# A change to a kernel

A Trainium2 kernel in Tile. Each change is traced through the code before it is run; then its result is given, and at the end why.

## The inputs

From the reference program:

~~~python
kernel_name = 'mk_flamingo_gated_d2_seqx_r4_206e28'
~~~

The reference program's inputs, by name, type and shape:

~~~text
x: float32 [8, 256, 256]
ctx_1024: float32 [8, 256, 256]
mask_1x1xSxS2_ik0: int32 [1, 1, 256, 256]
mask_1x1xSxS2_if1: int32 [1, 1, 256, 256]
mask_BxS2_bf1: bool [8, 256]
g_xattn: float32 [2]
g_ffn: float32 [2]
L0_xattn_m1_wq: float32 [256, 256]
L0_xattn_m1_bq: float32 [256]
L0_xattn_m1_wk: float32 [256, 256]
L0_xattn_m1_bk: float32 [256]
L0_xattn_m1_wv: float32 [256, 256]
L0_xattn_m1_bv: float32 [256]
L0_xattn_m1_wo: float32 [256, 256]
L0_xattn_m1_bo: float32 [256]
L0_xattn_ln1_g: float32 [256]
L0_xattn_ln1_b: float32 [256]
L0_xattn_m2_wq: float32 [256, 256]
L0_xattn_m2_bq: float32 [256]
L0_xattn_m2_wk: float32 [256, 256]
L0_xattn_m2_bk: float32 [256]
L0_xattn_m2_wv: float32 [256, 256]
L0_xattn_m2_bv: float32 [256]
L0_xattn_m2_wo: float32 [256, 256]
L0_xattn_m2_bo: float32 [256]
L0_xattn_ln2_g: float32 [256]
L0_xattn_ln2_b: float32 [256]
L0_xattn_ff_w1: float32 [256, 1024]
L0_xattn_ff_b1: float32 [1024]
L0_xattn_ff_w2: float32 [1024, 256]
L0_xattn_ff_b2: float32 [256]
L0_xattn_ln3_g: float32 [256]
L0_xattn_ln3_b: float32 [256]
L0_ffn_W1: float32 [8, 256, 1024]
L0_ffn_b1: float32 [8, 1024]
L0_ffn_W2: float32 [8, 1024, 256]
L0_ffn_b2: float32 [8, 256]
L0_ffn_Wg: float32 [256, 8]
L0_ffn_bg: float32 [8]
L1_xattn_Wq: float32 [256, 256]
L1_xattn_bq: float32 [256]
L1_xattn_Wkv: float32 [256, 512]
L1_xattn_bkv: float32 [512]
L1_xattn_Wo: float32 [256, 256]
L1_xattn_bo: float32 [256]
L1_ffn_router_W: float32 [256, 8]
L1_ffn_router_b: float32 [8]
L1_ffn_W1: float32 [8, 256, 1024]
L1_ffn_b1: float32 [8, 1024]
L1_ffn_W2: float32 [8, 1024, 256]
L1_ffn_b2: float32 [8, 256]
~~~

## The kernel

This version passes the check below. Lines that stand in the diff are not repeated here, as marked.

~~~python
# ... lines 1 to 10 stand in the diff
PSUM = bass.MemoryType.PSUM
P = 128
B, S, D = 8, 256, 256
# ... lines 14 to 19 stand in the diff
BIG = 3e38
ROWS = [
    "L0_xattn_m1_bv", "L0_xattn_m1_bo", "L0_xattn_ln1_g", "L0_xattn_ln1_b",
    "L0_xattn_m2_bv", "L0_xattn_m2_bo", "L0_xattn_ln2_g", "L0_xattn_ln2_b",
    "L0_xattn_ff_b2", "L0_xattn_ln3_g", "L0_xattn_ln3_b",
    "L1_xattn_bq", "L1_xattn_bo",
# ... lines 26 to 37 stand in the diff
        nc.sync.dma_start(out=t, in_=a["x"][b].rearrange("(t p) d -> p t d", p=P))
        x_sb.append(t)
    ident = const.tile([P, P], F32, tag="ident", name="ident")
    make_identity(nc, ident)
    mhalf = const.tile([P, 2], F32, tag="mhalf", name="mhalf")
    nc.gpsimd.memset(mhalf, -0.5)
    shp = const.tile([P, 2 + 32 + NE], F32, tag="shp", name="shp")
    nc.sync.dma_start(out=shp, in_=a["shape_consts"])
    m_par = (shp[:, 0:1], shp[:, 1:2])
    cos = shp[:, 2:18].rearrange("p (t f) -> p t f", t=2)
    sin = shp[:, 18:34].rearrange("p (t f) -> p t f", t=2)
    rev = shp[:, 34 : 34 + NE]
    cols_in = const.tile([16, P], F32, tag="cols_in", name="cols_in")
    nc.sync.dma_start(out=cols_in, in_=a["cols"])
    rows = const.tile([P, len(ROWS), D], F32, tag="rows", name="rows")
    nc.sync.dma_start(out=rows, in_=a["rows"].partition_broadcast(P))
    row = {n: rows[:, i, :] for i, n in enumerate(ROWS)}
    bkv = const.tile([P, 2 * D], F32, tag="bkv", name="bkv")
    nc.sync.dma_start(out=bkv, in_=a["L1_xattn_bkv"].partition_broadcast(P))
    bg = [const.tile([P, NE], F32, tag=f"bg{i}", name=f"bg{i}") for i in range(2)]
    nc.sync.dma_start(out=bg[0], in_=a["L0_ffn_bg"].partition_broadcast(P))
    nc.sync.dma_start(out=bg[1], in_=a["L1_ffn_router_b"].partition_broadcast(P))
    def load_w(pool, name, n_out):
        k = a[name].shape[0] // P
        w = pool.tile([P, k, n_out], F32, tag=name, name=name)
        nc.sync.dma_start(out=w, in_=a[name].rearrange("(k p) n -> p k n", p=P))
        return w
    g_in = const.tile([P, 4], F32, tag="g_in", name="g_in")
    nc.sync.dma_start(out=g_in[:, 0:2], in_=a["g_xattn"].partition_broadcast(P))
    nc.sync.dma_start(out=g_in[:, 2:4], in_=a["g_ffn"].partition_broadcast(P))
# ... lines 68 to 76 stand in the diff
        mk = pool.tile(shape, F32, tag="mk" + tag, name="mk" + tag)
        nc.vector.tensor_scalar(mk, raw, 0.0, None, ALU.not_equal)
# ... lines 79 to 99 stand in the diff
        any_k = sp.tile([P, B], F32, tag="any_k", name="any_k")
# ... lines 101 to 112 stand in the diff
            self.work, self.small, self.psum = work, small, psum
        def mm_psum(self, name):
            return self.psum.tile([P, 2, D], F32, tag="mm", name=name, bufs=2)
        def layernorm(self, dst, src):
            st = self.small.tile([P, 2, 6], F32, tag="ln_st", name="ln_st")
            mv = self.small.tile([P, 2, 2], F32, tag="ln_mv", name="ln_mv")
            ve = self.small.tile([P, 2], F32, tag="ln_ve", name="ln_ve")
            rs = self.small.tile([P, 2], F32, tag="ln_rs", name="ln_rs")
            for t in range(2):
                nc.vector.bn_stats(st[:, t, :], src[:, t, :])
                nc.vector.bn_aggr(mv[:, t, :], st[:, t, :])
            nc.vector.tensor_scalar(ve, mv[:, :, 1], EPS, None, ALU.add)
            nc.gpsimd.tensor_tensor(rs, ve, mhalf, ALU.pow)
            for t in range(2):
                nc.vector.tensor_scalar(
                    dst[:, t, :], src[:, t, :], mv[:, t, 0:1], rs[:, t : t + 1], ALU.subtract, ALU.mult
                )
        def transpose_ps(self, src, name):
            ps = self.mm_psum(name)
            for k in range(2):
                for t in range(2):
                    nc.tensor.transpose(ps[:, k, t * P : (t + 1) * P], src[:, t, k * P : (k + 1) * P], ident)
            return ps
        def transpose(self, dst, src):
            nc.scalar.copy(dst, self.transpose_ps(src, "tr_ps"))
        def transposed(self, src, tag):
            dst = self.work.tile([P, 2, S], F32, tag=tag, name=tag)
            self.transpose(dst, src)
            return dst
        def proj_T(self, w, xT):
            ps = self.mm_psum("projT_ps")
            for o in range(2):
                for k in range(2):
                    nc.tensor.matmul(
                        ps[:, o, :], w[:, k, o * P : (o + 1) * P], xT[:, k, :], start=(k == 0), stop=(k == 1)
                    )
            return ps
        def proj(self, xT, w, cs=slice(0, D)):
            ps = self.mm_psum("proj_ps")
            n = xT.shape[1]
            for t in range(2):
                for k in range(n):
                    nc.tensor.matmul(
                        ps[:, t, :], xT[:, k, t * P : (t + 1) * P], w[:, k, cs], start=(k == 0), stop=(k == n - 1)
                    )
            return ps
        def keys(self, ps, bias=None):
            kT = [self.work.tile([P, 2, S], F32, tag=f"kT{j}", name=f"kT{j}") for j in range(2)]
            for j in range(2):
                for o in range(2):
                    if bias is None:
                        nc.vector.tensor_scalar(kT[j][:, o, :], ps[:, o, :], m_par[j], None, ALU.mult)
                    else:
                        nc.vector.tensor_scalar(
                            kT[j][:, o, :], ps[:, o, :], bias[:, o : o + 1], m_par[j], ALU.add, ALU.mult
                        )
            return kT
        def add_row(self, dst, src, r):
            nc.vector.tensor_tensor(dst, src, r.unsqueeze(1).to_broadcast([P, 2, D]), ALU.add)
        def heads(self, qT, kT, v, cap, scale, fix=None):
            o_sb = self.work.tile([P, 2, D], F32, tag="o_sb", name="o_sb")
            for t in range(2):
                o_ps = self.psum.tile([P, H, HD], F32, tag="o", name="o_ps", bufs=1)
                sums = self.small.tile([P, H], F32, tag="sums", name="sums")
                for i in range(H // 2):
                    c, r = i // 4, 32 * (i % 4)
                    s_ps = self.psum.tile([P, 2, S], F32, tag="s", name="s_ps", bufs=3)
                    for j in range(2):
                        nc.tensor.matmul(
                            s_ps[:, j, :],
                            qT[r : r + 32, c, t * P : (t + 1) * P],
                            kT[j][r : r + 32, c, :],
                            start=True,
                            stop=True,
                        )
                    sm = self.work.tile([P, 2, S], F32, tag="sm", name="sm", bufs=3)
                    nc.vector.tensor_tensor(sm, s_ps, cap[:, t : t + 1, :].to_broadcast([P, 2, S]), ALU.min)
                    nm = self.small.tile([P, 2], F32, tag="nm", name="nm")
                    nc.vector.tensor_reduce(nm, sm, AX.X, ALU.max, negate=True)
                    if scale != 1.0:
                        nms = self.small.tile([P, 2], F32, tag="nms", name="nms")
                        nc.vector.tensor_scalar(nms, nm, scale, None, ALU.mult)
                        nm = nms
                    p = self.work.tile([P, 2, S], F32, tag="p", name="p", bufs=3)
                    for j in range(2):
                        h = 2 * i + j
                        nc.scalar.activation(
                            p[:, j, :], sm[:, j, :], AF.Exp, bias=nm[:, j : j + 1], scale=scale,
                            accum_out=sums[:, h : h + 1],
                        )
                    pt_ps = self.psum.tile([P, 2, 2, P], F32, tag="pt", name="pt_ps", bufs=2)
                    for j in range(2):
                        for k in range(2):
                            nc.tensor.transpose(pt_ps[:, j, k, :], p[:, j, k * P : (k + 1) * P], ident)
                    pt = self.work.tile([P, 2, 2, P], F32, tag="pt", name="pt", bufs=3)
                    if i % 4 == 3:
                        nc.vector.tensor_copy(pt, pt_ps)
                    else:
                        nc.scalar.copy(pt, pt_ps)
                    for j in range(2):
                        h = 2 * i + j
                        for k in range(2):
                            nc.tensor.matmul(
                                o_ps[:, h, :], pt[:, j, k, :], v[:, k, h * HD : (h + 1) * HD],
                                start=(k == 0), stop=(k == 1),
                            )
                rec = self.small.tile([P, H], F32, tag="rec", name="rec")
                nc.vector.reciprocal(rec, sums)
                if fix is not None:
                    recf = self.small.tile([P, H], F32, tag="recf", name="recf")
                    nc.vector.tensor_scalar(recf, rec, fix, None, ALU.mult)
                    rec = recf
                nc.vector.tensor_tensor(
                    o_sb[:, t, :].rearrange("p (h d) -> p h d", h=H),
                    o_ps,
                    rec.unsqueeze(2).to_broadcast([P, H, HD]),
# ... lines 229 to 242 stand in the diff
                return self.small.tile([P, 2, n] if n > 1 else [P, 2], F32, tag=tag, name=tag)
            def all_e(x):
                return x.unsqueeze(2).to_broadcast(shape)
            V = nc.vector
            V.tensor_tensor(lg, ps[:, :, 0:NE], bg[layer].unsqueeze(1).to_broadcast(shape), ALU.add)
            mx, den, rden = sm("mx", 1), sm("den", 1), sm("rden", 1)
            V.tensor_reduce(mx, lg, AX.X, ALU.max)
            V.tensor_tensor(lg, lg, all_e(mx), ALU.subtract)
            ex, pr = sm("ex"), sm("pr")
            nc.scalar.activation(ex, lg, AF.Exp)
            V.tensor_reduce(den, ex, AX.X, ALU.add)
            V.reciprocal(rden, den)
            V.tensor_tensor(pr, ex, all_e(rden), ALU.mult)
            def top(p, n):
                m, key, km, oh = sm(f"m{n}", 1), sm(f"key{n}"), sm(f"km{n}", 1), sm(f"oh{n}")
                V.tensor_reduce(m, p, AX.X, ALU.max)
                V.tensor_tensor(key, p, all_e(m), ALU.is_equal)
                V.tensor_tensor(key, key, rev.unsqueeze(1).to_broadcast(shape), ALU.mult)
# ... lines 261 to 339 stand in the diff
        k = Blocks(work, small, psum)
        w = {n: load_w(w0, n, D) for n in WEIGHTS}
        ff1 = load_w(w0, "L0_xattn_ff_w1", FF)
        ff2 = load_w(w0, "L0_xattn_ff_w2", D)
        for b in range(B):
            at = slice(b * S, (b + 1) * S)
            nc.sync.dma_start(out=ctxT[:, :, at], in_=a["ctxT"][:, at].rearrange("(k p) t -> p k t", p=P))
        def wt(tag):
            return work.tile([P, 2, D], F32, tag=tag, name=tag)
        def mha(m, q_in_T, kv_T, cap):
            pre = f"L0_xattn_{m}_"
            qT = wt("qT")
            cq, ck = COLS[pre + "bq"], COLS[pre + "bk"]
            ps = k.proj_T(w[pre + "wq"], q_in_T)
            for o in range(2):
                nc.scalar.activation(qT[:, o, :], ps[:, o, :], AF.Identity, bias=cols[:, cq + o : cq + o + 1])
            kT = k.keys(k.proj_T(w[pre + "wk"], kv_T), cols[:, ck : ck + 2])
            v = wt("v")
            k.add_row(v, k.proj(kv_T, w[pre + "wv"]), row[pre + "bv"])
            oT = k.heads(qT, kT, v, cap, 1.0)
            return k.proj(oT, w[pre + "wo"]), row[pre + "bo"]
        def add_norm(tag, xin, ps, bias, n):
            r, y = wt("r"), wt(tag)
            k.add_row(r, ps, bias)
            nc.gpsimd.tensor_tensor(r, r, xin, ALU.add)
            z = wt("z")
            k.layernorm(z, r)
            for t in range(2):
                nc.gpsimd.tensor_tensor(z[:, t, :], z[:, t, :], row[f"L0_xattn_ln{n}_g"], ALU.mult)
                nc.gpsimd.tensor_tensor(y[:, t, :], z[:, t, :], row[f"L0_xattn_ln{n}_b"], ALU.add)
            return y
        for b in range(B):
            at = slice(b * S, (b + 1) * S)
            x0 = wt("x0")
            k.layernorm(x0, x_sb[b])
            x0T = k.transposed(x0, "xT")
            x2 = add_norm("x2", x0, *mha("m1", x0T, x0T, cap_self), 1)
            x2T = k.transposed(x2, "xT")
            x4 = add_norm("x4", x2, *mha("m2", x2T, ctxT[:, :, at], cap_src), 2)
            x4T = k.transposed(x4, "xT")
            hT = work.tile([P, NF, S], F32, tag="ffh", name="ffh")
            for f in range(NF):
                if f % 2 == 0:
                    ps = k.mm_psum("ff_ps")
                for c in range(2):
                    nc.tensor.matmul(
                        ps[:, f % 2, :], ff1[:, c, f * P : (f + 1) * P], x4T[:, c, :], start=(c == 0), stop=(c == 1)
                    )
                cb = COLS["L0_xattn_ff_b1"] + f
                nc.scalar.activation(hT[:, f, :], ps[:, f % 2, :], AF.Relu, bias=cols[:, cb : cb + 1])
# ... lines 390 to 396 stand in the diff
        k = Blocks(work, small, psum)
        wq = load_w(w1, "L1_xattn_Wq", D)
        wkv = load_w(w1, "L1_xattn_Wkv", 2 * D)
        wo = load_w(w1, "L1_xattn_Wo", D)
        def wt(tag):
            return work.tile([P, 2, D], F32, tag=tag, name=tag)
        def rotated(src, tag, eng):
            dst = wt(tag)
            sv = src.rearrange("p t (h f i) -> p t h f i", h=H, i=2)
            dv = dst.rearrange("p t (h f i) -> p t h f i", h=H, i=2)
            tmp = [work.tile([P, H, HD // 2], F32, tag=f"{tag}{j}", name=f"{tag}{j}") for j in range(2)]
            for t in range(2):
                c, s = (z[:, t : t + 1, :].to_broadcast([P, H, HD // 2]) for z in (cos, sin))
                te, to = sv[:, t, :, :, 0], sv[:, t, :, :, 1]
                for j, (x, y, op) in enumerate(((c, s, ALU.subtract), (s, c, ALU.add))):
                    eng.tensor_tensor(tmp[0], te, x, ALU.mult)
                    eng.tensor_tensor(tmp[1], to, y, ALU.mult)
                    eng.tensor_tensor(dv[:, t, :, :, j], tmp[0], tmp[1], op)
            return dst
        for b in range(B):
            at = slice(b * S, (b + 1) * S)
            cT = ctxT[:, :, at]
            kb, v = wt("kb"), wt("v")
            k.add_row(kb, k.proj(cT, wkv, slice(0, D)), bkv[:, 0:D])
            k.add_row(v, k.proj(cT, wkv, slice(D, 2 * D)), bkv[:, D : 2 * D])
            kT = k.keys(k.transpose_ps(rotated(kb, "kr", nc.gpsimd), "kT_ps"))
            xn = wt("xn")
            k.layernorm(xn, x_sb[b])
            xT = k.transposed(xn, "xT")
            qb = wt("qb")
            k.add_row(qb, k.proj(xT, wq), row["L1_xattn_bq"])
            qT = k.transposed(rotated(qb, "qr", nc.vector), "qT")
            cap = cap_ctx[:, b : b + 1, :].to_broadcast([P, 2, S])
            oT = k.heads(qT, kT, v, cap, 64**-0.5, nanfix[:, b : b + 1])
            r = wt("r")
# ... lines 432 to 438 stand in the diff
    f = np.float32
    odd = (np.arange(P) // HD) % 2
    inv_freq = (f(1.0) / np.power(f(10000.0), np.arange(0, HD, 2, dtype=f) / f(HD))).astype(f)
    pos = f(10.0) * (np.arange(S, dtype=f) / f(S))
# ... lines 443 to 448 stand in the diff
    from concourse.bass_utils import run_bass_kernel_spmd
# ... lines 450 to 455 stand in the diff
    }
    for n, v in given.items():
        if n not in ROWS and n not in COLS and n != "ctx_1024":
            arrays[n] = np.ascontiguousarray(v.view(np.uint8) if v.dtype == np.bool_ else v)
    nc = bacc.Bacc("TRN2", target_bir_lowering=False, num_devices=1)
    args = {
        n: nc.dram_tensor(f"in_{n}", v.shape, mybir.dt.from_np(v.dtype), kind="ExternalInput").ap()
        for n, v in arrays.items()
    }
    out = nc.dram_tensor("out_x", (B, S, D), F32, kind="ExternalOutput").ap()
    with tile.TileContext(nc) as tc:
        flamingo_kernel(tc, args, out)
    r = run_bass_kernel_spmd(nc, [{f"in_{n}": v for n, v in arrays.items()}], core_ids=[0])
    return r.results[0]["out_x"]
~~~

## The check

Each version is built for the chip and then run in the instruction-level simulator with its race detector on. The run must end, and the outputs must be finite and agree with the reference within bounds. A version can fail by a data race, a semaphore race, a deadlock, NaN or inf, wrong values, a read of memory that it has not written, or a refusal by the build. The simulator fills memory that was never written with NaN and refuses most reads of bytes that still belong to an earlier tile. Tile gives a tile its slot at its first write; tiles of one tag take their slots in the order in which the code first writes them, while other ready work may be reordered; a deadlock over slots is found when the kernel is built. The race detector takes semaphore waits and drains, with what follows from them, as order. Queue order serves between TensorE's matmuls and transposes, except in the row-tile case below; on another engine it does not order a compute instruction's write after an earlier compute instruction's read, whatever the distance. It also counts as data races, when nothing orders them, two engines on one PSUM bank and 32-partition quadrant, reads included; two matmuls from different row tiles of one tiling mode into one bank and quadrant; and two Pool instructions in which different Q7 cores both read or both write the same 16 partitions, the cores being counted from each operand's start partition. A wait on an engine's compute instruction covers its earlier compute instructions. Most reads of SBUF or PSUM bytes last written under another tensor's name are refused, padding included.

## Change 1, to the kernel above

~~~diff
--- before.py
+++ after.py
@@ -1,10 +1,13 @@
 from contextlib import ExitStack
 import concourse.bass as bass
 import concourse.tile as tile
-from concourse import mybir
+from concourse import bass_isa, mybir
 from concourse.masks import make_identity
 from concourse._compat import with_exitstack
 F32 = mybir.dt.float32
+F16 = mybir.dt.float16
+BF16 = mybir.dt.bfloat16
+I32 = mybir.dt.int32
 AF = mybir.ActivationFunctionType
 ALU = mybir.AluOpType
 AX = mybir.AxisListType
@@ -14,6 +17,7 @@
 H, HD = 16, 16
 FF = 1024
 NE = 8
+NB = 2
 T = B * S
 NF = FF // P
 EPS = 1e-5
@@ -26,12 +30,267 @@
 ]
 COLS = {"L0_xattn_m1_bq": 0, "L0_xattn_m1_bk": 2, "L0_xattn_m2_bq": 4, "L0_xattn_m2_bk": 6, "L0_xattn_ff_b1": 8}
 WEIGHTS = [f"L0_xattn_{m}_{w}" for m in ("m1", "m2") for w in ("wq", "wk", "wv", "wo")]
+class Moe:
+    ROW = 2 * NF * 2 * D + 536
+    TILES = (2 * T // P + NE - 1, T // P + NE - 1)
+    def __init__(self, ctx, tc, a, const, ident, tg):
+        self.tc, self.nc, self.a, self.ident, self.tg = tc, tc.nc, a, ident, tg
+        nc = self.nc
+        dram = ctx.enter_context(tc.tile_pool(name="moe_dram", bufs=1, space=bass.MemoryType.DRAM))
+        self.table = [dram.tile([NE, P, self.ROW // 2], F32, tag=f"tab{l}", name=f"tab{l}") for l in range(2)]
+        self.xs = dram.tile([NE * T, D], F32, tag="xs", name="xs")
+        self.ys = [dram.tile([self.TILES[l] * P, D], F32, tag=f"ys{l}", name=f"ys{l}") for l in range(2)]
+        def c(shape, tag, dt=F32):
+            return const.tile(shape, dt, tag=tag, name=tag)
+        self.wb = [c([P, self.ROW // 2], f"wb{i}") for i in range(NB)]
+        mc = c([P, 2 * NE + NE * NE + 40], "mc")
+        nc.sync.dma_start(out=mc, in_=a["moe_consts"])
+        self.eoff = mc[:, 0:NE]
+        self.lower = mc[:, 2 * NE : 2 * NE + NE * NE].rearrange("p (e f) -> p e f", e=NE)
+        self.jj = mc[:, 2 * NE + NE * NE :]
+        tri = c([P, 2, P], "tri")
+        nc.sync.dma_start(out=tri, in_=a["tri"])
+        self.tri = c([P, 2, P], "tri16", F16)
+        nc.vector.tensor_copy(self.tri, tri)
+        self.gate = [c([P, 2 * B], f"gate{i}") for i in range(2)]
+        self.oh = [c([P, 2 * B, NE], f"ohs{i}") for i in range(2)]
+        self.pos = c([P, 2 * B, NE], "pos")
+        self.base = [c([P, NE], f"base{l}") for l in range(2)]
+        self.mhalf = c([P, 2], "mhalf2")
+        nc.gpsimd.memset(self.mhalf, -0.5)
+        for l in range(2):
+            nc.gpsimd.memset(self.base[l], 0.0)
+        zero = c([P, 2048], "zero")
+        nc.gpsimd.memset(zero, 0.0)
+        for i in range(NE * T // 1024):
+            nc.sync.dma_start(
+                out=self.xs[i * 1024 : (i + 1) * 1024, :].rearrange("(p r) d -> p (r d)", p=P), in_=zero
+            )
+    def dispatch(self, b, layer, xn, ohs, small, mm_psum):
+        nc, V = self.nc, self.nc.vector
+        two = slice(2 * b, 2 * b + 2)
+        oh = small.tile([P, 2, NE], F16, tag="oh16", name="oh16")
+        for c, o in enumerate(ohs):
+            nc.gpsimd.tensor_copy(self.oh[c][:, two, :], o)
+        if len(ohs) == 2:
+            V.tensor_tensor(oh, ohs[0], ohs[1], ALU.add)
+        else:
+            V.tensor_copy(oh, ohs[0])
+        ps = mm_psum("rank_ps")
+        before, ones = self.tri[:, 0, :], self.tri[:, 1, :]
+        for i, terms in enumerate((((before, 0),), ((before, 1), (ones, 0)), ((ones, 0), (ones, 1)))):
+            for k, (m, t) in enumerate(terms):
+                nc.tensor.matmul(
+                    ps[:, 0, i * NE : (i + 1) * NE], m, oh[:, t, :], start=(k == 0), stop=(k == len(terms) - 1)
+                )
+        base, pos = self.base[layer], self.pos[:, two, :]
+        bc = [P, 2, NE]
+        V.tensor_tensor(
+            pos, ps[:, 0, 0 : 2 * NE].rearrange("p (t e) -> p t e", t=2), base.unsqueeze(1).to_broadcast(bc), ALU.add
+        )
+        V.tensor_tensor(base, base, ps[:, 0, 2 * NE : 3 * NE], ALU.add)
+        row = small.tile(bc, F32, tag="row", name="row")
+        V.tensor_tensor(row, pos, self.eoff.unsqueeze(1).to_broadcast(bc), ALU.add)
+        at = small.tile([P, 2, 2], F32, tag="at", name="at")
+        sel = small.tile([P, 2, 2, NE], F32, tag="sel", name="sel")
+        n = len(ohs)
+        for c, o in enumerate(ohs):
+            V.tensor_tensor(sel[:, c], row, o, ALU.mult)
+        V.tensor_reduce(at[:, 0:n, :], sel[:, 0:n], AX.X, ALU.add)
+        ati = small.tile([P, 2, 2], I32, tag="ati", name="ati")
+        V.tensor_copy(ati[:, 0:n, :], at[:, 0:n, :])
+        for c in range(n):
+            for t in range(2):
+                nc.gpsimd.indirect_dma_start(
+                    out=self.xs,
+                    out_offset=bass.IndirectOffsetOnAxis(ap=ati[:, c, t : t + 1], axis=0),
+                    in_=xn[:, t, :],
+                    in_offset=None,
+                )
+    def prepare(self, layer):
+        nc, tc, a = self.nc, self.tc, self.a
+        V = nc.vector
+        pre = f"L{layer}_ffn_"
+        with tc.tile_pool(name=f"prep{layer}", bufs=2) as sp, tc.tile_pool(
+            name=f"prep_ps{layer}", bufs=1, space=PSUM
+        ) as pp:
+            aux = sp.tile([P, NE, 10], F32, tag="aux", name="aux", bufs=1)
+            raw = sp.tile([NE * NF, P], F32, tag="b1raw", name="b1raw", bufs=1)
+            nc.sync.dma_start(out=raw, in_=a[pre + "b1"].rearrange("e (f p) -> (e f) p", p=P))
+            ps = pp.tile([P, NE, NF], F32, tag="b1", name="b1_ps")
+            nc.tensor.transpose(ps, raw, self.ident[: NE * NF, : NE * NF])
+            mb = sp.tile([P, NE], F32, tag="mb", name="mb", bufs=1)
+            V.tensor_reduce(mb, ps, AX.X, ALU.max, apply_absolute_value=True)
+            b1 = sp.tile([P, NE, NF], F32, tag="b1c", name="b1c", bufs=1)
+            V.tensor_copy(b1, ps)
+            mball = sp.tile([P, NE], F32, tag="mball", name="mball", bufs=1)
+            nc.gpsimd.partition_all_reduce(mball, mb, P, bass_isa.ReduceOp.max)
+            f32_row = self.table[layer].bitcast(F32) if False else None
+            for e in range(NE):
+                nc.sync.dma_start(
+                    out=self.table[layer][e, :, 4096:4352], in_=a[pre + "b2"][e : e + 1, :].partition_broadcast(P) if False else a[pre + "b2"][e].partition_broadcast(P)
+                )
+                ss = sp.tile([P, 2], F32, tag="ss", name="ss")
+                w, hl = [], []
+                for i, n in enumerate(("W1", "W2")):
+                    wi = sp.tile([P, 2048], F32, tag="w" + n, name="w" + n)
+                    if i == 0:
+                        src, dst = a[pre + n][e].rearrange("(k p) f -> p k f", p=P), wi.rearrange("p (k f) -> p k f", k=2)
+                    else:
+                        src, dst = a[pre + n][e].rearrange("(f p) d -> p f d", p=P), wi.rearrange("p (f d) -> p f d", f=NF)
+                    nc.sync.dma_start(out=dst, in_=src)
+                    h = sp.tile([P, 2, 2048], F16, tag="h" + n, name="h" + n)
+                    nc.scalar.activation(h[:, 0, :].bitcast(BF16), wi, AF.Square, accum_out=ss[:, i : i + 1])
+                    w.append(wi)
+                    hl.append(h)
+                ssa = sp.tile([P, 2], F32, tag="ssa", name="ssa")
+                nc.gpsimd.partition_all_reduce(ssa, ss, P, bass_isa.ReduceOp.add)
+                V.tensor_scalar(ssa, ssa, 1e-30, 1e36, ALU.max, ALU.min)
+                sc = sp.tile([P, 8], F32, tag="sc", name="sc")
+                V.memset(sc, 1.0) if False else None
+                rn = sp.tile([P, 2], F32, tag="rn", name="rn")
+                nc.gpsimd.tensor_tensor(rn, ssa, self.mhalf, ALU.pow)
+                q = sp.tile([P, 2], F32, tag="q", name="q")
+                V.tensor_scalar(q.bitcast(I32), rn.bitcast(I32), 0x7F800000, None, ALU.bitwise_and)
+                V.tensor_scalar(sc[:, 0:2], q, 2.0**14, None, ALU.mult)
+                V.reciprocal(sc[:, 2:4], sc[:, 0:2])
+                bd = sp.tile([P, 1], F32, tag="bd", name="bd")
+                V.scalar_tensor_tensor(bd, sc[:, 2:3], 2.0**19, mball[:, e : e + 1], ALU.mult, ALU.add)
+                V.tensor_scalar(bd.bitcast(I32), bd.bitcast(I32), 0x7F800000, None, ALU.bitwise_and)
+                V.reciprocal(sc[:, 4:5], bd)
+                V.tensor_scalar(sc[:, 4:5], sc[:, 4:5], 2.0**13, None, ALU.mult)
+                V.reciprocal(sc[:, 5:6], sc[:, 4:5])
+                V.tensor_scalar(aux[:, e, 0:NF], b1[:, e, :], sc[:, 4:5], None, ALU.mult)
+                V.scalar_tensor_tensor(aux[:, e, 8:9], sc[:, 2:3], 2.0**-4, sc[:, 4:5], ALU.mult, ALU.mult)
+                V.tensor_tensor(aux[:, e, 9:10], sc[:, 3:4], sc[:, 5:6], ALU.mult)
+                for i in range(2):
+                    nc.scalar.activation(hl[i][:, 0, :], w[i], AF.Copy, scale=sc[:, i : i + 1])
+                    V.scalar_tensor_tensor(hl[i][:, 1, :], w[i], sc[:, i : i + 1], hl[i][:, 0, :], ALU.mult, ALU.subtract)
+                    nc.sync.dma_start(out=self.table[layer][e, :, i * 2048 : (i + 1) * 2048], in_=hl[i].rearrange("p l n -> p (l n)").bitcast(F32))
+            nc.sync.dma_start(
+                out=self.table[layer][:, :, 4352:4362].rearrange("e p c -> p e c"), in_=aux
+            )
+    def run(self, layer, x_sb):
+        nc, tc, V = self.nc, self.tc, self.nc.vector
+        J, nch = self.TILES[layer], 2 - layer
+        with tc.tile_pool(name=f"moe{layer}", bufs=2) as mp, tc.tile_pool(
+            name=f"moe_ps{layer}", bufs=2, space=PSUM
+        ) as mps:
+            def sm(shape, tag, dt=F32):
+                return mp.tile(shape, dt, tag=tag, name=tag, bufs=1)
+            n = sm([P, NE], "n")
+            V.tensor_scalar(n, self.base[layer], float(P - 1), None, ALU.add)
+            ni = sm([P, NE], "ni", I32)
+            V.tensor_copy(ni, n)
+            V.tensor_scalar(ni, ni, 7, None, ALU.logical_shift_right)
+            cnt = sm([P, NE], "cnt")
+            V.tensor_copy(cnt, ni)
+            prod = sm([P, NE, NE], "prod")
+            V.tensor_tensor(prod, self.lower, cnt.unsqueeze(1).to_broadcast([P, NE, NE]), ALU.mult)
+            cum = sm([P, NE], "cum")
+            V.tensor_reduce(cum, prod, AX.X, ALU.add)
+            tb = sm([P, NE], "tb")
+            V.tensor_tensor(tb, cum, cnt, ALU.subtract)
+            V.tensor_scalar(tb, tb, float(P), None, ALU.mult)
+            one = slice(0, 1)
+            le = sm([1, J, NE], "le")
+            V.tensor_tensor(
+                le, cum[one].unsqueeze(1).to_broadcast([1, J, NE]),
+                self.jj[one, 0:J].unsqueeze(2).to_broadcast([1, J, NE]), ALU.is_le,
+            )
+            ej, tj, use, row = (sm([1, J], t) for t in ("ej", "tj", "use", "rowj"))
+            V.tensor_reduce(ej, le, AX.X, ALU.add)
+            V.tensor_tensor(le, le, cnt[one].unsqueeze(1).to_broadcast([1, J, NE]), ALU.mult)
+            V.tensor_reduce(tj, le, AX.X, ALU.add)
+            V.tensor_scalar(use, ej, NE - 0.5, None, ALU.is_lt)
+            V.tensor_tensor(tj, self.jj[one, 0:J], tj, ALU.subtract)
+            V.scalar_tensor_tensor(row, ej, float(T // P), tj, ALU.mult, ALU.add)
+            V.scalar_tensor_tensor(row, row, float(P), use, ALU.mult, ALU.mult)
+            regs = sm([1, 3, J], "regs", I32)
+            V.tensor_copy(regs[:, 0, :], row)
+            V.tensor_scalar(ej, ej, NE - 1.0, None, ALU.min)
+            V.tensor_copy(regs[:, 1, :], ej)
+            new = sm([1, J], "new")
+            V.memset(new, 1.0)
+            V.tensor_tensor(new[:, NB:J], ej[:, NB:J], ej[:, 0 : J - NB], ALU.not_equal)
+            V.tensor_copy(regs[:, 2, :], new)
+            yi = [sm([P, 2 * B], f"yi{c}", I32) for c in range(nch)]
+            yp = sm([P, 2 * B, NE], "yp")
+            V.tensor_tensor(yp, self.pos, tb.unsqueeze(1).to_broadcast([P, 2 * B, NE]), ALU.add)
+            for c in range(nch):
+                yf = sm([P, 2 * B], f"yf{c}")
+                ys = sm([P, 2 * B, NE], f"ysel{c}")
+                V.tensor_tensor(ys, yp, self.oh[c], ALU.mult)
+                V.tensor_reduce(yf, ys, AX.X, ALU.add)
+                V.tensor_copy(yi[c], yf)
+            last = None
+            for j in range(J):
+                pin = ExitStack()
+                if last is not None:
+                    pin.enter_context(tc.issue_after(last.ins if hasattr(last, "ins") else last))
+                wb = self.wb[j % NB]
+                e = nc.sync.value_load(regs[0:1, 1, j : j + 1], min_val=0, max_val=NE - 1)
+                new_e = nc.sync.value_load(regs[0:1, 2, j : j + 1], min_val=0, max_val=1)
+                nc.sync.dma_start(
+                    out=wb, in_=self.table[layer][bass.ds(e, 1)].rearrange("e p n -> p (e n)"), cond=new_e, cond_hint=False
+                )
+                r = nc.sync.value_load(regs[0:1, 0, j : j + 1], min_val=0, max_val=NE * T - P)
+                xj = mp.tile([P, D], F32, tag="xj", name="xj", bufs=3)
+                last = nc.sync.dma_start(out=xj, in_=self.xs[bass.ds(r, P), :])
+                pin.close()
+                ps = mps.tile([P, 2, P], F32, tag="xT", name="xT_ps")
+                for k in range(2):
+                    nc.tensor.transpose(ps[:, k, :], xj[:, k * P : (k + 1) * P], self.ident)
+                xt = mp.tile([P, 2, 2, P], F16, tag="xt", name="xt")
+                nc.scalar.activation(xt[:, 0], ps, AF.Copy, scale=16.0)
+                V.scalar_tensor_tensor(xt[:, 1], ps, 16.0, xt[:, 0], ALU.mult, ALU.subtract)
+                w1 = wb[:, 0:2048].bitcast(F16).rearrange("p (l k f) -> p l k f", l=2, k=2)
+                w2 = wb[:, 2048:4096].bitcast(F16).rearrange("p (l f d) -> p l f d", l=2, f=NF)
+                aux = wb[:, 4096:4364]
+                hh = mp.tile([P, 2, NF, P], F16, tag="hh", name="hh")
+                for q in range(2):
+                    hp = mps.tile([P, 4, P], F32, tag="h", name="h_ps", bufs=4)
+                    for f in range(4):
+                        fs = slice((4 * q + f) * P, (4 * q + f + 1) * P)
+                        i = 0
+                        for k in range(2):
+                            for lw, lx in ((0, 0), (0, 1), (1, 0)):
+                                nc.tensor.matmul(hp[:, f, :], w1[:, lw, k, fs], xt[:, lx, k, :], start=(i == 0), stop=(i == 5))
+                                i += 1
+                    t = mp.tile([P, 4, P], F32, tag="ht", name="ht")
+                    V.scalar_tensor_tensor(
+                        t, hp, aux[:, 264:265],
+                        aux[:, 256 + 4 * q : 260 + 4 * q].unsqueeze(2).to_broadcast([P, 4, P]), ALU.mult, ALU.add,
+                    )
+                    fs = slice(4 * q, 4 * q + 4)
+                    nc.scalar.activation(hh[:, 0, fs, :], t, AF.Relu)
+                    V.scalar_tensor_tensor(hh[:, 1, fs, :], t, 0.0, hh[:, 0, fs, :], ALU.max, ALU.subtract)
+                yps = mps.tile([P, D], F32, tag="y", name="y_ps")
+                i = 0
+                for f in range(NF):
+                    for lh, lw in ((0, 0), (0, 1), (1, 0)):
+                        nc.tensor.matmul(yps, hh[:, lh, f, :], w2[:, lw, f, :], start=(i == 0), stop=(i == 3 * NF - 1))
+                        i += 1
+                y = mp.tile([P, D], F32, tag="y", name="y")
+                V.scalar_tensor_tensor(y, yps, aux[:, 265:266], aux[:, 0:D], ALU.mult, ALU.add)
+                nc.sync.dma_start(out=self.ys[layer][j * P : (j + 1) * P, :], in_=y)
+            for b in range(B):
+                for t in range(2):
+                    for c in range(nch):
+                        y = mp.tile([P, D], F32, tag="yg", name="yg", bufs=4)
+                        nc.gpsimd.indirect_dma_start(
+                            out=y, out_offset=None, in_=self.ys[layer],
+                            in_offset=bass.IndirectOffsetOnAxis(ap=yi[c][:, 2 * b + t : 2 * b + t + 1], axis=0),
+                        )
+                        V.scalar_tensor_tensor(
+                            x_sb[b][:, t, :], y, self.gate[c][:, 2 * b + t : 2 * b + t + 1], x_sb[b][:, t, :],
+                            ALU.mult, ALU.add,
+                        )
 @with_exitstack
 def flamingo_kernel(ctx: ExitStack, tc: tile.TileContext, a: dict, out: bass.AP):
     nc = tc.nc
     const = ctx.enter_context(tc.tile_pool(name="const", bufs=1))
     xpool = ctx.enter_context(tc.tile_pool(name="xpool", bufs=1))
-    wpool = ctx.enter_context(tc.tile_pool(name="moew", bufs=2))
     x_sb = []
     for b in range(B):
         t = xpool.tile([P, 2, D], F32, tag=f"x{b}", name=f"x{b}")
@@ -68,9 +327,7 @@
     tg = const.tile([P, 4], F32, tag="tg", name="tg")
     nc.scalar.activation(tg, g_in, AF.Tanh)
     ctxT = const.tile([P, 2, T], F32, tag="ctxT", name="ctxT")
-    xnT = const.tile([P, 2, T], F32, tag="xnT", name="xnT")
-    gates = const.tile([P, 4, 4, 32], F32, tag="gates", name="gates")
-    nc.gpsimd.memset(gates, 0.0)
+    moe = Moe(ctx, tc, a, const, ident, tg)
     def make_cap(pool, tag, shape, src, low):
         raw = pool.tile(shape, src.dtype, tag="raw" + tag, name="raw" + tag)
         nc.sync.dma_start(out=raw, in_=src)
@@ -79,21 +336,12 @@
         cap = const.tile(shape, F32, tag="cap" + tag, name="cap" + tag)
         nc.vector.tensor_scalar(cap, mk, BIG, low, ALU.mult, ALU.add)
         return mk, cap
-    b1T = []
     cols = const.tile([P, 16], F32, tag="cols", name="cols")
     nanfix = const.tile([P, B], F32, tag="nanfix", name="nanfix")
     with tc.tile_pool(name="setup", bufs=1) as sp, tc.tile_pool(name="setup_ps", bufs=1, space=PSUM) as spp:
         ps = spp.tile([P, 16], F32, tag="c", name="cols_ps")
         nc.tensor.transpose(ps, cols_in, ident[:16, :16])
         nc.vector.tensor_copy(cols, ps)
-        for i, n in enumerate(("L0_ffn_b1", "L1_ffn_b1")):
-            raw = sp.tile([NE * NF, P], F32, tag=f"b1_{i}", name=f"b1raw_{i}")
-            nc.sync.dma_start(out=raw, in_=a[n].rearrange("e (f p) -> (e f) p", p=P))
-            ps = spp.tile([P, NE * NF], F32, tag=f"b{i}", name=f"b1ps_{i}")
-            nc.tensor.transpose(ps, raw, ident[: NE * NF, : NE * NF])
-            t = const.tile([P, NE * NF], F32, tag=f"b1T{i}", name=f"b1T{i}")
-            nc.vector.tensor_copy(t, ps)
-            b1T.append(t)
         _, cap_self = make_cap(sp, "s", [P, 2, S], a["mask_1x1xSxS2_ik0"][0, 0].rearrange("(t p) k -> p t k", p=P), -1e9)
         _, cap_src = make_cap(sp, "c", [P, 2, S], a["mask_1x1xSxS2_if1"][0, 0].rearrange("(t p) k -> p t k", p=P), -1e9)
         mk, cap_ctx = make_cap(sp, "x", [P, B, S], a["mask_BxS2_bf1"].partition_broadcast(P), -1e30)
@@ -101,12 +349,6 @@
         nc.vector.tensor_reduce(any_k, mk, AX.X, ALU.max)
         nc.vector.reciprocal(nanfix, any_k)
         nc.vector.tensor_tensor(nanfix, nanfix, any_k, ALU.mult)
-    b2 = []
-    for i, n in enumerate(("L0_ffn_b2", "L1_ffn_b2")):
-        t = const.tile([P, D], F32, tag=f"b2_{i}", name=f"b2_{i}")
-        for j in range(4):
-            nc.sync.dma_start(out=t[32 * j : 32 * j + NE, :], in_=a[n])
-        b2.append(t)
     wg = [load_w(const, "L0_ffn_Wg", NE), load_w(const, "L1_ffn_router_W", NE)]
     class Blocks:
         def __init__(self, work, small, psum):
@@ -229,14 +471,13 @@
                     ALU.mult,
                 )
             return self.transposed(o_sb, "oT")
-        def router(self, b, layer):
+        def router(self, b, layer, xnT):
             ps = self.mm_psum("lg_ps")
             lg = self.small.tile([P, 2, NE], F32, tag="lg", name="lg")
             for t in range(2):
-                at = b * S + t * P
                 for k in range(2):
                     nc.tensor.matmul(
-                        ps[:, t, 0:NE], xnT[:, k, at : at + P], wg[layer][:, k, :], start=(k == 0), stop=(k == 1)
+                        ps[:, t, 0:NE], xnT[:, k, t * P : (t + 1) * P], wg[layer][:, k, :], start=(k == 0), stop=(k == 1)
                     )
             shape = [P, 2, NE]
             def sm(tag, n=NE):
@@ -261,79 +502,25 @@
                 V.tensor_reduce(km, key, AX.X, ALU.max)
                 V.tensor_tensor(oh, key, all_e(km), ALU.is_equal)
                 return m, oh
-            dst = gates[:, 2 * (b // 4) : 2 * (b // 4) + 2, b % 4, 0:NE]
             m1, oh1 = top(pr, 1)
             if layer == 1:
-                w1 = sm("w1", 1)
-                V.tensor_scalar(w1, m1, tg[:, 3:4], None, ALU.mult)
-                V.tensor_tensor(dst, oh1, all_e(w1), ALU.mult)
-                return
+                V.tensor_scalar(moe.gate[0][:, 2 * b : 2 * b + 2], m1, tg[:, 3:4], None, ALU.mult)
+                return [oh1]
             rest = sm("rest")
             V.scalar_tensor_tensor(rest, oh1, -2.0, pr, ALU.mult, ALU.add)
             m2, oh2 = top(rest, 2)
-            tot, rtot, w1, w2 = sm("tot", 1), sm("rtot", 1), sm("w1", 1), sm("w2", 1)
+            tot, rtot = sm("tot", 1), sm("rtot", 1)
             V.tensor_tensor(tot, m1, m2, ALU.add)
             V.reciprocal(rtot, tot)
             V.tensor_scalar(rtot, rtot, tg[:, 2:3], None, ALU.mult)
-            V.tensor_tensor(w1, m1, rtot, ALU.mult)
-            V.tensor_tensor(w2, m2, rtot, ALU.mult)
-            V.tensor_tensor(oh1, oh1, all_e(w1), ALU.mult)
-            V.tensor_tensor(oh2, oh2, all_e(w2), ALU.mult)
-            V.tensor_tensor(dst, oh1, oh2, ALU.add)
+            V.tensor_tensor(moe.gate[0][:, 2 * b : 2 * b + 2], m1, rtot, ALU.mult)
+            V.tensor_tensor(moe.gate[1][:, 2 * b : 2 * b + 2], m2, rtot, ALU.mult)
+            return [oh1, oh2]
         def before_moe(self, b, layer):
-            xn = self.work.tile([P, 2, D], F32, tag="xn", name="xn")
+            xn = self.work.tile([P, 2, D], F32, tag="xn", name="xn", bufs=2)
             self.layernorm(xn, x_sb[b])
-            self.transpose(xnT[:, :, b * S : (b + 1) * S], xn)
-            self.router(b, layer)
-    def moe(layer):
-        pre = f"L{layer}_ffn_"
-        with tc.tile_pool(name=f"moe{layer}", bufs=2) as mp, tc.tile_pool(
-            name=f"moe{layer}_ps", bufs=4, space=PSUM
-        ) as mps:
-            gT = mp.tile([P, 4, P], F32, tag="gT", name="gT", bufs=1)
-            ps = mps.tile([P, 4, P], F32, tag="y", name="gT_ps")
-            for g in range(4):
-                nc.tensor.transpose(ps[:, g, :], gates[:, g, :, :].rearrange("p t e -> p (t e)"), ident)
-            nc.vector.tensor_copy(gT, ps)
-            for b in range(B):
-                yp = mps.tile([P, 2, D], F32, tag="y", name="y_ps")
-                r = 32 * (b % 4)
-                for t in range(2):
-                    nc.tensor.matmul(
-                        yp[:, t, :], gT[r : r + NE, 2 * (b // 4) + t, :], b2[layer][r : r + NE, :], start=True, stop=True
-                    )
-                nc.vector.tensor_tensor(x_sb[b], x_sb[b], yp, ALU.add)
-            for e in range(NE):
-                w1 = wpool.tile([P, 2, FF], F32, tag="w1", name="w1")
-                w2 = wpool.tile([P, NF, D], F32, tag="w2", name="w2")
-                nc.sync.dma_start(out=w1, in_=a[pre + "W1"][e].rearrange("(k p) f -> p k f", p=P))
-                nc.sync.dma_start(out=w2, in_=a[pre + "W2"][e].rearrange("(f p) d -> p f d", p=P))
-                for q in range(T // 512):
-                    hT = mp.tile([P, NF, 512], F32, tag="hT", name="hT")
-                    for f in range(NF):
-                        hp = mps.tile([P, 512], F32, tag="h", name="h_ps")
-                        for k in range(2):
-                            nc.tensor.matmul(
-                                hp, w1[:, k, f * P : (f + 1) * P], xnT[:, k, q * 512 : (q + 1) * 512],
-                                start=(k == 0), stop=(k == 1),
-                            )
-                        nc.scalar.activation(
-                            hT[:, f, :], hp, AF.Relu, bias=b1T[layer][:, e * NF + f : e * NF + f + 1]
-                        )
-                    for b in (2 * q, 2 * q + 1):
-                        yp = mps.tile([P, 2, D], F32, tag="y", name="y_ps")
-                        for t in range(2):
-                            at = (2 * (b % 2) + t) * P
-                            for f in range(NF):
-                                nc.tensor.matmul(
-                                    yp[:, t, :], hT[:, f, at : at + P], w2[:, f, :],
-                                    start=(f == 0), stop=(f == NF - 1),
-                                )
-                        for t in range(2):
-                            nc.vector.scalar_tensor_tensor(
-                                x_sb[b][:, t, :], yp[:, t, :], gates[:, 2 * (b // 4) + t, b % 4, e : e + 1],
-                                x_sb[b][:, t, :], ALU.mult, ALU.add,
-                            )
+            xnT = self.transposed(xn, "xnT")
+            moe.dispatch(b, layer, xn, self.router(b, layer, xnT), self.small, self.mm_psum)
     with tc.tile_pool(name="w0", bufs=1) as w0, tc.tile_pool(name="work0", bufs=1) as work, tc.tile_pool(
         name="small0", bufs=3
     ) as small, tc.tile_pool(name="ps0", bufs=1, space=PSUM) as psum:
@@ -390,7 +577,8 @@
             y = add_norm("y", x4, k.proj(hT, ff2), row["L0_xattn_ff_b2"], 3)
             nc.vector.scalar_tensor_tensor(x_sb[b], y, tg[:, 0:1], x_sb[b], ALU.mult, ALU.add)
             k.before_moe(b, 0)
-    moe(0)
+    moe.prepare(0)
+    moe.run(0, x_sb)
     with tc.tile_pool(name="w1", bufs=1) as w1, tc.tile_pool(name="work1", bufs=2) as work, tc.tile_pool(
         name="small1", bufs=3
     ) as small, tc.tile_pool(name="ps1", bufs=1, space=PSUM) as psum:
@@ -432,7 +620,8 @@
             k.add_row(r, k.proj(oT, wo), row["L1_xattn_bo"])
             nc.vector.scalar_tensor_tensor(x_sb[b], r, tg[:, 1:2], x_sb[b], ALU.mult, ALU.add)
             k.before_moe(b, 1)
-    moe(1)
+    moe.prepare(1)
+    moe.run(1, x_sb)
     for b in range(B):
         nc.sync.dma_start(out=out[b].rearrange("(t p) d -> p t d", p=P), in_=x_sb[b])
 def _shape_consts(np):
@@ -443,6 +632,15 @@
     ang = (pos[:, None] * inv_freq).reshape(2, P, HD // 2).transpose(1, 0, 2).reshape(P, HD)
     rev = np.broadcast_to(NE - np.arange(NE), (P, NE))
     return np.concatenate([(1 - odd)[:, None], odd[:, None], np.cos(ang), np.sin(ang), rev], axis=1).astype(f)
+def _moe_consts(np):
+    f = np.float32
+    eoff = np.arange(NE) * T
+    lower = np.tril(np.ones((NE, NE))).reshape(-1)
+    jj = np.arange(40)
+    return np.broadcast_to(np.concatenate([eoff, eoff, lower, jj]), (P, 2 * NE + NE * NE + 40)).astype(f)
+def _tri(np):
+    before = np.triu(np.ones((P, P)), 1)
+    return np.stack([before, np.ones((P, P))], axis=1).astype(np.float32)
 def kernel(**inputs):
     import numpy as np
     import concourse.bacc as bacc
@@ -450,6 +648,8 @@
     given = {n: np.asarray(v) for n, v in inputs.items()}
     arrays = {
         "shape_consts": _shape_consts(np),
+        "moe_consts": _moe_consts(np),
+        "tri": _tri(np),
         "rows": np.stack([given[n] for n in ROWS]),
         "cols": np.concatenate([given[n].reshape(-1, P) for n in COLS]),
         "ctxT": np.ascontiguousarray(given["ctx_1024"].reshape(T, D).T),
~~~

### Trace

1. The diff, in order.
- Header: imports `bass_isa`, adds F16/BF16/I32, `NB = 2`.
- `Moe.__init__`: DRAM tiles `table`, `xs`, `ys`; const tiles `wb0/1`, `mc`, `tri`, `tri16`, `gate`, `oh`, `pos`, `base`, `mhalf2`, `zero`.
- `dispatch`: rank matmuls in an "mm" bank, row indices, scatter into `xs`.
- `prepare`: split f16 weights, biases and scales written to `table`.
- `run`: tile schedule, register loads, conditional `wb` load, matmuls, gather.
- Kernel body: removes `wpool`, `xnT`, `gates`, `b1T`, `b2`, old `moe`; adds tag "xnT" and `bufs=2` on "xn".
- Router: returns one-hots and writes `moe.gate`.
- Host: `_moe_consts`, `_tri` and their arrays.

2. Constants. `TILES` = 32+7 = 39 and 16+7 = 23; `jj` has 40 entries, enough. `mc` is 16+64+40 = 120 columns, and the host concatenates 8+8+64+40 = 120. `_tri` stacks on axis 1 to [128,2,128], matching. Each zero fill covers 1024 rows × 256 = 128 × 2048; 16 trips cover all 16384 rows of `xs`. Padding rows of expert tiles therefore read zeros, or in layer 1 finite older rows.

3. Space. The new const tiles take 2·17456 for `wb`, 8192 for `zero`, and about 4 KiB more, near 47 KB. Removed are 32768 + 16384 + 2048 + 2048 + 512, about 54 KB. "xn" and "xnT" return a few KiB. In `prepare` the two weight tags and two h tags at two buffers of 8192 bytes take 65536 with the work pools closed. PSUM in `run`: xT 2 + h 4 + y 2 = 8 banks, exactly all; `prep_ps` has closed.

4. Rank groups. Do `start=True` matmuls sharing a bank destroy each other? The three groups use columns 0–7, 8–15 and 16–23 and run one after another; the Trainium skill says that `first_mm` clears bits, not data, and each earlier group is finished. `before[k,m]` is 1 for m>k, so row m counts earlier tokens; t=1 adds all of t=0. `base` then grows by the third group. Values hold.

5. Scatter. `row = pos + eoff`, eoff = e·2048, pos < 2048, so rows stay under 16384 and are unique. `ati` is int32 with the n chosen slots written before use. The DRAM tile is tracked, so fills and scatters get waits. `xn` at two buffers is released after its scatters.

6. Schedule in `run`. `cum` uses the lower triangle. For j=0, `le` counts experts whose cumulative count is at most 0, giving the first nonempty one. A middle j gives expert `ej` and local tile `tj = j - sum`; the row is (16·ej + tj)·128. For an unused last j=38, ej=8 gives use=0 and row 0, with the expert clamped to 7. `new` is 1 for j=0,1, then compares ej[j] with ej[j-2], which is what `wb[j % 2]` holds. A skipped load keeps valid contents. `last` only adds queue order on sync, toward earlier work, so no cycle appears.

7. PSUM sharing. `xT_ps` is read by ScalarE, then by VectorE; the second instruction takes `xt[:, 0]`, written by the first, so it is ordered. `h_ps` and `y_ps` have one reader each. `hp` groups of 6 matmuls and the `yps` group of 24 have one start each.

8. Scaling. `q` is a power of two at most 1/norm, so |w|·q·2^14 ≤ 2^14, in f16 range. `bd` before masking is at least 32·norm + bias bound; masking at most halves it, and |h| ≤ 16·norm + bias, so h·sc4 stays near 2^14 or below. `aux[8]` undoes 16·sc0, and `aux[9]` undoes sc1·sc4. Finite f16 pairs viewed as F32 have no all-ones exponent.

9. Table row layout. `ROW = 2 * NF * 2 * D + 536` = 8192 + 536 = 8728, so each row has `ROW // 2` = 4364 fp32 columns. Which are written? For i=0 columns 0–2047, for i=1 columns 2048–4095, from `i * 2048 : (i + 1) * 2048`. Bias goes to `4096:4352`. The last store goes to `4352:4362`, ten columns from `aux` [P, NE, 10]. Columns 4362 and 4363 are written nowhere, for any expert or layer; 536 halves are 268 words while 256+10 = 266 are filled.

10. Is that tail read? `nc.sync.dma_start(out=wb, in_=self.table[layer][bass.ds(e, 1)].rearrange("e p n -> p (e n)"), ...)` moves the entire row, 4364 columns, into the [P, 4364] `wb`. No slice leaves out the tail. At j=0 `new` is 1, so the load certainly runs and reads 8 unwritten bytes on each of 128 partition rows. No compute touches them: `aux` is used at 0–255, 256–263, 264 and 265. Output values would be unharmed, but the check counts the read itself, and the never-written bytes are NaN.

11. Other columns in the same style. `sc[:, 6:8]` is unwritten, but reads stop at column 5. `at` and `sel` are read only up to n. `ys` is written for every j, and gather rows `pos + tb` lie inside. In layer 1 `ohs` has one entry and `nch` is 1, so `oh[1]` is not read.

12. Operand forms left open: a 3-D output for `transpose` of `raw`, and `AF.Copy` with a pointer scale. The ScalarE pointer scale is supported by the engine per the Trainium skill; the builder's check on the 3-D output is not shown, and the element count 64 matches.

13. Weighing. Indices, ranges, slots and banks close. The one definite defect is the two-column tail of `table`, read by the first `wb` load on every schedule. The forecast is a refusal for reading unwritten DRAM; a pass remains possible if a plain copy of unused bytes is tolerated.

Verdict before the run: it reads memory that it has not written, or goes out of bounds (chance of passing: 30 in 100).

### Result

The version produced NaN or inf.

~~~text
NonfiniteError: tab0_104 has 256 nan elements, 0.045829514207149404%
~~~

## Trying a fix

Steps 9 and 10 already name this fault. The message's 256 nan elements in tab0_104 are the two unwritten columns 4362 and 4363 on 128 partition rows. The printed 0.0458 percent is 256 of 128 · 4364, one expert's slice, as the `wb` load reads it. The row must end at 4362.

~~~diff
--- before.py
+++ after.py
@@ -32,5 +32,5 @@
 WEIGHTS = [f"L0_xattn_{m}_{w}" for m in ("m1", "m2") for w in ("wq", "wk", "wv", "wo")]
 class Moe:
-    ROW = 2 * NF * 2 * D + 536
+    ROW = 2 * NF * 2 * D + 532
     TILES = (2 * T // P + NE - 1, T // P + NE - 1)
     def __init__(self, ctx, tc, a, const, ident, tg):
@@ -247,5 +247,5 @@
                 w1 = wb[:, 0:2048].bitcast(F16).rearrange("p (l k f) -> p l k f", l=2, k=2)
                 w2 = wb[:, 2048:4096].bitcast(F16).rearrange("p (l f d) -> p l f d", l=2, f=NF)
-                aux = wb[:, 4096:4364]
+                aux = wb[:, 4096:4362]
                 hh = mp.tile([P, 2, NF, P], F16, tag="hh", name="hh")
                 for q in range(2):
~~~

With 532 the row is 8724 // 2 = 4362 columns, and 4096 + 256 + 10 fills all of them, so the whole-row load into `wb` finds every byte written in both layers. The highest column used, 265 of `aux`, stays inside. The contents of the two `wb` tiles shrink by 16 bytes a partition in all. The first message stopped the run early, so a race or a wrong value in `run` or its gather may still be hidden, but the traced indices and banks close. Chance of passing: 77 in 100.

The patched version passed the check.

The pass confirms the cause: every column of `table` that the `wb` load reads is now written. It removes the read that the check objects to, but it only quiets the check: no instruction used the two columns, so the computed values are the same. It adds no order and gives up no overlap and no part of the change. "The row must end at 4362" is too strong: filling the two spare columns would also do. The `aux` hunk only follows the new width, and no run tested either alone. The patched version was not run on a chip.

## Why change 1 failed

The deciding rule, that never-written memory holds NaN, comes from the check's description, and the message shows that such a read ends the run even where no instruction uses the bytes. That the j=0 load raised it is likely, since the message names no instruction. Before the change there was no packed row: weights and biases were loaded straight from input arrays.

On a chip (not run) the two columns would land in `wb` and no instruction uses them. Only the checker objects.

The trace in hindsight. The trace reached the cause in steps 9 and 10. One wording is false: step 13's "a refusal for reading unwritten DRAM"; the run ended with `NonfiniteError`, the non-finite test on the table's data, not a refusal of unwritten memory. The patched version keeps the 3-D transpose output and the `AF.Copy` pointer scale that step 12 left open, so those doubts are settled for build and simulator. The run showed no second fault, and no deciding line was left out.

To carry over. Where a packed DRAM row is sized by one constant and filled by several stores, add the stored column ranges against the row width whenever a load moves the whole row, even if the spare columns are never used.
